# A change to a kernel

A Trainium2 kernel in raw Bass. Each change is traced through the code before it is run; then its result is given, and at the end why.

## The inputs

The reference program's inputs, by name, type and shape:

~~~text
x: float32 [4, 256, 128]
ctx_1024: float32 [4, 512, 128]
L0_attn_Wq: float32 [128, 128]
L0_attn_bq: float32 [128]
L0_attn_Wk: float32 [128, 128]
L0_attn_bk: float32 [128]
L0_attn_Wv: float32 [128, 128]
L0_attn_bv: float32 [128]
L0_attn_Wo: float32 [128, 128]
L0_attn_bo: float32 [128]
L0_xattn_Wq: float32 [128, 128]
L0_xattn_bq: float32 [128]
L0_xattn_Wk: float32 [128, 128]
L0_xattn_bk: float32 [128]
L0_xattn_Wv: float32 [128, 128]
L0_xattn_bv: float32 [128]
L0_ffn_Wr: float32 [8, 128]
L0_ffn_br: float32 [8]
L0_ffn_W1: float32 [8, 512, 128]
L0_ffn_b1: float32 [8, 512]
L0_ffn_W2: float32 [8, 128, 512]
L0_ffn_b2: float32 [8, 128]
~~~

## The kernel

This version passes the check below. Parts that the changes do not touch are left out, as marked.

~~~python
from contextlib import ExitStack
import concourse.bass as bass
from concourse import mybir
F32 = mybir.dt.float32
BF16 = mybir.dt.bfloat16
I32 = mybir.dt.int32
U32 = mybir.dt.uint32
ALU = mybir.AluOpType
ACT = mybir.ActivationFunctionType
AX = mybir.AxisListType
P = 128
B, S, D = 4, 256, 128
NT = S // P
TILES = B * NT
H = 16
DK = D // H
SK = 512
KT = SK // P
E, FF = 8, 512
FC = FF // P
PARTS = 3
STEP = 4
SHIFT = STEP * PARTS * DK
HOMES = ([(0, 3), (1, 4), (2,)], [(0,), (1,), (2,)])
STORES = [sum(len(homes) for homes in side) for side in HOMES]
PICKS = H
GROUP = 4
assert PARTS < STEP and SHIFT + PICKS <= P
VW = 32
EPS = 1e-5
DECAY = 0.25
REGION = B * S + P
ROWS = E * REGION + P
XW = D + 4
NOBODY = 1 << 20
FT = (B * S - E) // P + E
FT_OFTEN = FT - 2
FX = FT - E
EBITS, EWORD = 3, 8
RBITS, RWORD = 7, 3
FTE = -(-FX // EWORD) * EWORD
FTR = -(-FX // RWORD) * RWORD
FTP = max(FTE, FTR)
assert E <= 1 << EBITS and ROWS // P <= 1 << RBITS
ZBUF = 4
ONE2 = 0x3F803F80
TCOLS = S + 2 * E
SHUT = -1e30
CEIL = 1e30
UNITS = [(0, 0, 4), (0, 4, 4), (1, 0, 8), (0, 8, 4), (0, 12, 4), (1, 8, 8)]
NU = len(UNITS)
KBUF = 3
EBUF = 7
EARLY = 3
SORTED = 2
RESIDUAL = ("max", 2, 0)
START = [("proj", 0, 0), ("proj", 1, 0), ("rouse", 0, 0), ("ctx", 0, 0), ("ctx", 1, 0), ("ctx", 2, 0)]
LATER = [("max", 0, 0), ("max", 0, 1), ("rouse", 1, 2), ("max", 0, 2), ("rouse", 1, 2), ("max", 0, 3), ("rouse", 1, 2), ("max", 0, 4), ("rouse", 1, 2), ("shift", 0, 0), ("max", 0, 5),
         ("proj", 2, 0), ("exp", 0, 0), ("exp", 0, 1), ("exp", 0, 2), ("max", 1, 0), ("max", 1, 1),
         ("shift", 0, 1), ("pv", 0, 0), ("max", 1, 2), ("exp", 0, 3), ("exp", 0, 4), ("exp", 0, 5),
         ("shift", 1, 0), ("pv", 0, 1), ("max", 1, 3), ("max", 1, 4), ("ctx", 3, 0), ("max", 1, 5), ("exp", 1, 0),
         ("pv", 0, 2), ("pv", 0, 3), ("proj", 3, 0), ("max", 2, 0), ("max", 2, 1), ("shift", 1, 1), ("max", 2, 2),
         ("max", 2, 3), ("evac", 0, 0), ("max", 2, 4), ("shift", 2, 0), ("max", 2, 5), ("turn", 0, 0),
         ("exp", 1, 1), ("exp", 1, 2), ("exp", 1, 3), ("back", 0, 0), ("exp", 1, 4), ("exp", 1, 5), ("pv", 1, 0),
# ... lines 65 to 67 left out
         ("max", 3, 2), ("back", 1, 0), ("max", 3, 3), ("max", 3, 4), ("out", 1, 0), ("shift", 3, 0), ("pv", 2, 1),
         ("max", 3, 5), ("exp", 3, 0), ("pv", 2, 2), ("pv", 2, 3), ("norm1", 1, 0), ("evac", 2, 0), ("exp", 3, 1),
         ("shift", 3, 1), ("cross", 0, 0), ("turn", 2, 0), ("norm2", 0, 0), ("exp", 3, 2), ("x1t", 1, 0),
         ("exp", 3, 3), ("exp", 3, 4), ("q2", 1, 0), ("back", 2, 0), ("exp", 3, 5), ("pv", 3, 0), ("pv", 3, 1),
         ("relu", 1, 0), ("out", 2, 0), ("norm1", 2, 0), ("pv", 3, 2), ("x2t", 0, 0), ("pv", 3, 3), ("evac", 3, 0),
         ("cross", 1, 0), ("x1t", 2, 0), ("turn", 3, 0), ("q2", 2, 0), ("turn", 3, 1), ("route", 0, 0),
         ("back", 3, 0), ("back", 3, 1), ("out", 3, 0), ("norm2", 1, 0), ("norm1", 3, 0), ("relu", 2, 0),
         ("out", 3, 1), ("x1t", 3, 0), ("x2t", 1, 0), ("rank", 0, 0), ("norm1", 3, 1), ("cross", 2, 0), ("mark", 0, 0),
         ("q2", 3, 0), ("x1t", 3, 1), ("route", 1, 0), ("norm2", 2, 0), ("q2", 3, 1), ("perm", 0, 0), ("relu", 3, 0),
         ("rank", 1, 0), ("x2t", 2, 0), ("relu", 3, 1), ("mark", 1, 0), ("route", 2, 0), ("cross", 3, 0), ("cross", 3, 1),
         ("norm2", 3, 0), ("rank", 2, 0), ("perm", 1, 0), ("x2t", 3, 0), ("norm2", 3, 1), ("mark", 2, 0), ("route", 3, 0), ("x2t", 3, 1),
         ("route", 3, 1), ("rank", 3, 0), ("rank", 3, 1), ("perm", 2, 0),
         ("mark", 3, 0), ("mark", 3, 1), ("perm", 3, 0), ("perm", 3, 1), ("warm", 3, 2)]
def schedule():
    return START + LATER
def expert_schedule(first, past):
    out = []
    if first < SORTED:
        out = [("sorted", i, 0) for i in range(SORTED)] + [("up", 0, 0)]
        for i in range(1, SORTED):
            out += [("up", i, 0), ("down", i - 1, 0)]
        out.append(("down", SORTED - 1, 0))
        first = SORTED
    out.append(("gather", first, 0))
    for i in range(first, past + 1):
        out += [("gather", i + 1, 0), ("up", i, 0)]
        if i > first:
            out.append(("down", i - 1, 0))
    return [p for p in out if p[1] < past]
USES = {"proj": "mmm", "ctx": "mm", "max": "s", "shift": "m", "exp": "s", "back": "m", "out": "m",
        "x1t": "m", "q2": "m", "relu": "s", "cross": "m", "x2t": "m", "route": "m", "rank": "m",
        "gather": "m", "up": "s", "down": "m"}
def slots(order):
    at = {"s": 0, "m": 0}
    out = {}
    for piece in order:
        for j, ring in enumerate(USES.get(piece[0], "")):
            out[(*piece, j)] = (at[ring] % 2, at[ring] // 2)
            at[ring] += 1
    return out
def decoder_kernel(nc, xtok, xT, ctxT, wts, cols, rows, w1T, w2T, b1c, b2r, tables, out):
# ... lines 109 to 112 left out
    WQ, WK, WV, WO, XQ, XK, XV, WR = range(8)
    BQ, BK, XBQ, XBK, BV = range(5)
    BO, XBV, BR = range(3)
    q_dram = nc.dram_tensor("q_dram", [B, STORES[0], DK, H, S], BF16, kind="Internal").ap()
    k_dram = nc.dram_tensor("k_dram", [B, STORES[1], DK, H, S], BF16, kind="Internal").ap()
    sorted_dram = nc.dram_tensor("sorted_dram", [ROWS, XW], F32, kind="Internal").ap()
    with ExitStack() as ctx:
        def sb(name, shape, dt=F32):
            return ctx.enter_context(nc.sbuf_tensor(name, shape, dt))
        def psum(name, cols_):
            return ctx.enter_context(nc.psum_tensor(name, [P, cols_], F32))
        def sem(name):
            return ctx.enter_context(nc.semaphore(name))
# ... lines 126 to 135 left out
        def W(i):
            return w_sb[:, i * D:(i + 1) * D] if i < WR else w_sb[:, WR * D:WR * D + E]
        def R(i):
            return rows_sb[:, i * D:(i + 1) * D] if i < BR else rows_sb[:, BR * D:BR * D + E]
# ... lines 140 to 142 left out
        before = sb("before", [P, P], BF16)
# ... lines 144 to 180 left out
        x2 = sb("x2", [P, TILES, XW])
        x2T = sb("x2T", [P, S])
        lg = sb("lg", [P, NT, E])
        lgmax = sb("lgmax", [P, NT])
        hot = sb("hot", [P, NT, E])
        hotb = sb("hotb", [P, TILES, E], BF16)
        slotf = sb("slotf", [P, TILES])
        places = sb("places", [P, P])
        onehot = sb("onehot", [P, TILES, SORTED, P])
        regionb = sb("regionb", [1, E], BF16)
        slot32 = sb("slot32", [P, TILES], I32)
        total = sb("total", [1, E])
        more = sb("more", [1, E, E])
        ntile = sb("ntile", [1, E])
        ends = sb("ends", [1, E])
        past = sb("past", [1, FTP, E])
# ... lines 197 to 203 left out
        rword32 = sb("rword32", [1, FTR // RWORD], I32)
        room = es[:, :, :].rearrange("p k n -> p (k n)")
        w1_room = kx[:, :, :, :].rearrange("p b h t -> p (b h t)").bitcast(F32)
        w1_t = [w1_room[:, i * FF:(i + 1) * FF] for i in range(FT)]
        at = 0
        hT = [room[:, at + k * FF:at + (k + 1) * FF] for k in range(2)]
        at += 2 * FF
        xsT = [room[:, at + k * P:at + (k + 1) * P] for k in range(2)]
        at += 2 * P
        zt = [room[:, at + k * D:at + (k + 1) * D] for k in range(ZBUF)]
        at += ZBUF * D
        xres = [room[:, at + k * D:at + (k + 1) * D] for k in range(2)]
        token_room = qx[:, :, :, :].rearrange("p b h t -> p (b h t)").bitcast(F32)
        xt = [token_room[:, i * XW:(i + 1) * XW] for i in range(FT)]
        yo = [token_room[:, FT * XW + i * D:FT * XW + (i + 1) * D] for i in range(FT)]
        st = [stats[:, k, :] for k in range(2)]
        mvt = sb("mvt", [P, ZBUF, 2])
        vart = sb("vart", [P, ZBUF])
        devt = sb("devt", [P, ZBUF])
        rstdt = sb("rstdt", [P, ZBUF])
        ps_s = [psum(f"ps_s{i}", 1024) for i in range(2)]
        ps_m = [psum(f"ps_m{i}", 512) for i in range(2)]
        ps_o = psum("ps_o", 1024)
        s_full = [sem(f"s_full{i}") for i in range(2)]
        s_free = [sem(f"s_free{i}") for i in range(2)]
        m_full = [sem(f"m_full{i}") for i in range(2)]
        m_free = [sem(f"m_free{i}") for i in range(2)]
        ring = {"s": (ps_s, s_full, s_free), "m": (ps_m, m_full, m_free)}
        ld_w = sem("ld_w")
        ld_rows = sem("ld_rows")
# ... lines 234 to 262 left out
        attn_ready = sem("attn_ready")
        x1_ready = sem("x1_ready")
        x2_ready = sem("x2_ready")
        hot_ready = sem("hot_ready")
        ranked = sem("ranked")
        blanked = sem("blanked")
        marked = sem("marked")
        sorted_ready = sem("sorted_ready")
        xs_ready = sem("xs_ready")
        blank_ready = sem("blank_ready")
        placed = sem("placed")
        table_ready = sem("table_ready")
        ld_b2 = sem("ld_b2")
        ld_tab = sem("ld_tab")
        xt_full = [sem(f"xt_full{i}") for i in range(FT)]
        w1_full = [sem(f"w1_full{i}") for i in range(FT)]
        yo_ready = sem("yo_ready")
        vart_ready = sem("vart_ready")
        devt_ready = sem("devt_ready")
        done = sem("done")
        block = ctx.enter_context(nc.Block())
        def filled(eng, name, piece, j=0):
            slot, n = place[(*piece, j)]
            eng.wait_ge(ring[name][1][slot], n + 1)
            return ring[name][0][slot], ring[name][2][slot]
        def taken(eng, name, piece, j=0):
            slot, n = place[(*piece, j)]
            eng.wait_ge(ring[name][2][slot], n + 1)
        def vacant(pe, name, piece, j=0):
            slot, n = place[(*piece, j)]
            if n:
                pe.wait_ge(ring[name][2][slot], n)
            return ring[name][0][slot], ring[name][1][slot]
        def word_values(eng, words, k, bits, per_word, top):
            word = eng.value_load(words[0:1, k:k + 1], min_val=0, max_val=(1 << bits * per_word) - 1)
            return [((word >> bits * i) & ((1 << bits) - 1)).with_bounds(min_val=0, max_val=top)
                    for i in range(per_word)]
        def tile_experts(eng):
            return list(range(E)) + [e for k in range(FTE // EWORD) for e in word_values(eng, eword32, k, EBITS, EWORD, E - 1)]
        def of_expert(i, expert, n):
            return slice(expert * n, (expert + 1) * n) if i < E else bass.ds(expert * n, n)
        def tile_count(eng):
            return eng.value_load(ntiles32[0:1, 0:1], min_val=0, max_val=FX)
        def load_w1(eng, i, expert):
            eng.dma_start(w1_t[i].rearrange("p (a f) -> p a f", a=1),
                          w1T.rearrange("p (e f) -> p e f", e=E)[:, of_expert(i, expert, 1), :]).then_inc(w1_full[i], 16)
        def store(eng, b, w, i):
            for home in HOMES[w][i]:
                eng.dma_start((q_dram, k_dram)[w][b, home].rearrange("d h t -> h d t"), parts[:, b % 2, w, i, :])\
                    .then_inc(stored[b][w], 16)
        def halves(b):
            return 2 if b == 0 else 1
        def spread_rows(eng, b, w, half):
            n = H // halves(b)
            heads = slice(half * n, (half + 1) * n)
            eng.wait_ge(stored[b][w], 16 * STORES[w])
            for c in range(PARTS):
                block = c if w == 0 else 0
                eng.dma_start((qx, kx)[w][c:SHIFT:STEP, b, heads, :],
                              (q_dram, k_dram)[w][b, block:block + PARTS, :, heads, :].rearrange("i d h t -> (i d) h t"))\
                    .then_inc(spread[b][half], 16)
        span = B * SK // 2
        @block.sync
        def _(sp):
# ... lines 327 to 331 left out
            def pick_one_head(b):
                sp.dma_start(kx[SHIFT:SHIFT + PICKS, b, :, :].rearrange("r (u h) t -> r u (h t)", u=2).bitcast(F32),
                             tables[0:PICKS, NTAB:NTAB + H * S // 4].unsqueeze(1).to_broadcast([PICKS, 2, H * S // 4]))\
                    .then_inc(pick_rows[b], 16)
            for piece in order:
                kind, b, u = piece
                if kind == "proj":
# ... lines 339 to 363 left out
                    if b == 2:
                        sp.dma_start(b1_sb[:, :], b1c).then_inc(ld_ffn, 16)
                        sp.wait_ge(blank_ready, 1)
                        sp.dma_start(sorted_dram[E * REGION:, :], blank[:, :]).then_inc(blanked, 16)
                if kind == "exp" and 0 <= NU * (b - 2) + u < E:
                    e = NU * (b - 2) + u
                    filled(sp, "s", piece)
                    sp.dma_start(sorted_dram[e * REGION:(e + 1) * REGION, :].rearrange("(p n) w -> p n w", p=P),
                                 blank[:, :].unsqueeze(1).to_broadcast([P, REGION // P, XW])).then_inc(blanked, 16)
                if kind == "pv" and b == B - 1:
                    sp.wait_ge(pv_done, 4 * b + u + 1)
# ... lines 375 to 379 left out
                    if u == 3:
                        sp.dma_start(b2_sb[:, :, :].rearrange("p e d -> p (e d)"), b2r.partition_broadcast(P))\
                            .then_inc(ld_b2, 16)
            def load_tokens(i, at):
                sp.dma_start(xt[i], at).then_inc(xt_full[i], 16)
            sp.wait_ge(placed, 16 * TILES)
            for e in range(E):
                load_tokens(e, sorted_dram[e * REGION:e * REGION + P, :])
            sp.wait_ge(table_ready, 1)
            experts = tile_experts(sp)
            filled(sp, "s", ("exp", B - 1, NU - 1))
            sp.wait_ge(table_ready, 2)
            blocks = [n for k in range(FTR // RWORD) for n in word_values(sp, rword32, k, RBITS, RWORD, E * REGION // P)]
            for i in range(E, FT_OFTEN):
                load_w1(sp, i, experts[i])
# ... lines 395 to 400 left out
        def _(pool):
            pool.dma_start(cols_sb[:, :], cols).then_inc(ld_cols, 16)
            signals = {}
            def own(ins, signal=pool_done):
                signals[signal.name] = signals.get(signal.name, 0) + 1
                ins.then_inc(signal, 1)
                pool.wait_ge(signal, signals[signal.name])
# ... lines 408 to 419 left out
            for b in range(1, B):
                for x in (kx, qx):
                    own(pool.memset(x[:, b, :, :].bitcast(U32), 0), cleared_rest)
            own(pool.memset(blank[:, :], 0.0))
            own(pool.memset(blank[:, D:D + 1].bitcast(I32), NOBODY), blank_ready)
            own(pool.memset(mhalf[:, :], -0.5))
            own(pool.iota(places[:, :].bitcast(I32), pattern=[[1, P]], base=0, channel_multiplier=0))
            own(pool.tensor_copy(places[:, :], places[:, :].bitcast(I32)))
            own(pool.memset(x2[:, :, D:XW], 0.0))
            own(pool.iota(x2[:, :, D].bitcast(I32), pattern=[[P, TILES]], base=0, channel_multiplier=1))
            own(pool.memset(onesb[:, :], 1.0))
            own(pool.affine_select(out=before[:, :], in_=onesb[:, :], compare_op=ALU.is_gt, fill=0.0, base=0,
                                   pattern=[[1, P]], channel_multiplier=-1))
            pool.wait_ge(ld_tab, 32)
            own(pool.tensor_copy(regionb[:, :], region[0:1, :]), consts)
# ... lines 435 to 439 left out
            for kind, b, u in order:
# ... lines 441 to 446 left out
                if kind == "rank":
# ... lines 448 to 450 left out
                    for n in [b * NT + t for t in tiles_of(b, u)]:
                        pool.indirect_dma_start(out=sorted_dram, out_offset=bass.IndirectOffsetOnAxis(ap=slot32[:, n:n + 1], axis=0),
                                                in_=x2[:, n, :], in_offset=None).then_inc(placed, 16)
            def write_tile(i):
                pool.wait_ge(yo_ready, i + 1)
                pool.indirect_dma_start(out=out, out_offset=bass.IndirectOffsetOnAxis(
                    ap=xt[i][:, D:D + 1].bitcast(I32), axis=0), in_=yo[i], in_offset=None,
                    bounds_check=B * S - 1, oob_is_err=False).then_inc(done, 16)
            def write_tiles(first, past):
                for i in range(first, past):
                    write_tile(i)
                pool.wait_ge(done, 16 * past)
            pool.wait_ge(table_ready, 1)
            count = tile_count(pool)
# ... lines 465 to 468 left out
        def _(act):
# ... lines 470 to 473 left out
            for piece in order:
# ... lines 475 to 512 left out
                if kind == "shift":
                    mt, free = filled(act, "m", piece)
                    for g in range(H // 2 // GROUP):
                        heads = slice(u * H // 2 + g * GROUP, u * H // 2 + (g + 1) * GROUP)
                        act.activation(qx[SHIFT:SHIFT + PICKS, b, heads, :],
                                       mt[SHIFT:SHIFT + PICKS, 0:S].unsqueeze(1).to_broadcast([PICKS, GROUP, S]), ACT.Copy)\
                            .then_inc(free if g else shifted[b], 1)
                if kind == "exp":
                    sc, free = filled(act, "s", piece)
                    k = NU * b + u
                    if k >= EBUF:
                        ob, ou = divmod(k - EBUF, NU)
                        act.wait_ge(pv_done, 4 * ob + (2 if ou < 3 else 4))
                    act.activation(es[:, k % EBUF, :], sc[:, :], ACT.Exp, scale=float(DK) ** -0.5).then_inc(free, 1)
                if kind == "evac":
                    act.wait_ge(pv_done, 4 * b + 4)
# ... lines 529 to 531 left out
                    act.activation(osb[:, 2:4, :], ps_o[:, 512:1024].rearrange("p (g q) -> p g q", g=2),
                                   ACT.Copy).then_inc(osb_ready, 1)
                if kind == "back":
                    at, free = filled(act, "m", piece)
                    qs = slice(tiles_of(b, u)[0] * P, (tiles_of(b, u)[-1] + 1) * P)
                    act.activation(attnT[:, qs], at[:, qs], ACT.Identity, bias=cols_sb[:, BV:BV + 1]).then_inc(free, 1)
                if kind == "x1t":
                    at, free = filled(act, "m", piece)
                    qs = slice(tiles_of(b, u)[0] * P, (tiles_of(b, u)[-1] + 1) * P)
                    act.activation(x1T[:, qs], at[:, qs], ACT.Copy).then_inc(free, 1)
                if kind == "q2":
                    at, free = filled(act, "m", piece)
# ... lines 544 to 550 left out
                if kind == "x2t":
                    at, free = filled(act, "m", piece)
                    qs = slice(tiles_of(b, u)[0] * P, (tiles_of(b, u)[-1] + 1) * P)
                    act.activation(x2T[:, qs], at[:, qs], ACT.Copy).then_inc(free, 1)
            act.activation(first_root[:, :], zero[:, :], ACT.Sqrt)
            act.wait_ge(ld_ffn, 16 * (4 + 1))
            experts = list(range(E))
            def deviation(i):
                act.wait_ge(vart_ready, i + 1)
                act.activation(devt[:, i % ZBUF:i % ZBUF + 1], vart[:, i % ZBUF:i % ZBUF + 1], ACT.Sqrt)\
                    .then_inc(devt_ready, 1)
            def tiles(first, past):
                for piece in expert_schedule(first, past):
                    kind, i, _u = piece
                    if kind == "sorted":
                        act.wait_ge(sorted_ready, 1)
                        act.activation(xsT[i % 2], ps_o[:, 512 + i * P:512 + (i + 1) * P], ACT.Copy).then_inc(xs_ready, 1)
                    if kind == "gather":
                        if i == SORTED:
                            act.wait_ge(table_ready, 1)
                            experts.extend(tile_experts(act)[E:])
                        at, free = filled(act, "m", piece)
                        if i >= 2:
                            filled(act, "s", ("up", i - 2, 0))
                        act.activation(xsT[i % 2], at[:, 0:P], ACT.Copy).then_inc(free, 1)
                    if kind == "up":
                        if i - 2 >= first:
                            deviation(i - 2)
                        at, free = filled(act, "s", piece)
                        if i >= 2:
                            filled(act, "m", ("down", i - 2, 0))
                        for c in range(FC):
                            ins = act.activation(hT[i % 2][:, c * P:(c + 1) * P], at[:, c * P:(c + 1) * P], ACT.Relu,
                                                 bias=b1_sb[:, bass.ds(experts[i] * FC + c, 1) if i >= E else slice(i * FC + c, i * FC + c + 1)])
                        ins.then_inc(free, 1)
                for i in range(past - 2, past):
                    deviation(i)
            tiles(*spans[0])
            with act.If(tile_count(act) > FT_OFTEN - E):
                tiles(*spans[1])
        @block.tensor
        def _(pe):
            pe.wait_ge(ld_x0, 16)
            pe.wait_ge(ld_qk, 16)
            def keep_warm(times):
                for _i in range(times):
                    pe.matmul(ps_o[:, 0:512], identb[:, :], maskb[:, :, :], start=True, stop=True)
            for piece in order:
                kind, b, u = piece
                if kind == "proj":
# ... lines 601 to 603 left out
                    for w in (WQ, WK):
                        y, full = vacant(pe, "m", piece, w)
                        pe.matmul(y[:, 0:S], W(w), xTb, start=True, stop=True).then_inc(full, 1)
                    if b == 0:
                        pe.wait_ge(ld_wv, 16)
# ... lines 609 to 612 left out
                if kind == "ctx":
# ... lines 614 to 616 left out
                    k2, full = vacant(pe, "m", piece, 0)
                    pe.matmul(k2[:, :], W(XK), cT, start=True, stop=True).then_inc(full, 1)
                    v, full = vacant(pe, "m", piece, 1)
                    for t in range(KT):
# ... lines 621 to 626 left out
                if kind == "max":
                    if u == 0:
                        pe.wait_ge(pick_rows[b], 16)
                    if u == 0 or b == 0 and u == NU // 2:
                        pe.wait_ge(spread[b][u // (NU // 2) if b == 0 else 0], 32 * PARTS)
                    sc, full = vacant(pe, "s", piece)
                    t, h0, _n = max_unit(u)
# ... lines 634 to 644 left out
                if kind == "warm":
                    pe.wait_ge(attn_ready, B + 1)
                    keep_warm(u)
                if kind == "shift":
# ... lines 649 to 668 left out
                if kind == "pv":
                    pe.wait_ge(p_ready, NU * b + (3 if u < 2 else 6))
                    if u == 0:
                        taken(pe, "m", ("proj", b, 0), 2)
                        if b:
                            pe.wait_ge(attn_ready, b)
                    for kt in range(NT):
                        for j in range(4):
# ... lines 677 to 689 left out
                if kind == "back":
                    pe.wait_ge(attn_ready, b + u + 1)
                    at, full = vacant(pe, "m", piece)
                    for t in tiles_of(b, u):
# ... lines 694 to 707 left out
                if kind == "q2":
                    taken(pe, "m", ("x1t", b, u))
                    at, full = vacant(pe, "m", piece)
                    qs = slice(tiles_of(b, u)[0] * P, (tiles_of(b, u)[-1] + 1) * P)
                    pe.matmul(at[:, qs], W(XQ), x1T[:, qs], start=True, stop=True).then_inc(full, 1)
                if kind == "relu":
                    taken(pe, "m", ("q2", b, u))
# ... lines 715 to 744 left out
                if kind == "rank":
# ... lines 746 to 751 left out
                    at, full = vacant(pe, "m", piece)
                    def add(t, lhsT, rhs, start=False, stop=False):
                        return pe.matmul(at[:, t * E:(t + 1) * E], lhsT, rhs, start=start, stop=stop, skip_group_check=True)
                    last = [NT] if b * NT + ts[-1] == TILES - 1 else []
# ... lines 756 to 761 left out
                    for t in ts + last:
                        for m in range(first, min(b * NT + t, TILES - 1)):
                            add(t, onesb[:, :], hotb[:, m, :])
                        if t < NT:
                            mm = add(t, before[:, :], hotb[:, b * NT + t, :], stop=(t == (ts + last)[-1]))
                        else:
                            mm = add(t, onesb[:, :], hotb[:, TILES - 1, :], stop=True)
                    mm.then_inc(full, 1)
                if kind == "perm":
                    pe.wait_ge(marked, b + u + 1)
                    pe.wait_ge(attn_ready, B + 1)
                    for n in [b * NT + t for t in tiles_of(b, u)]:
                        for e in range(SORTED):
                            mm = pe.matmul(ps_o[:, 512 + e * P:512 + (e + 1) * P], x2[:, n, 0:D], onehot[:, n, e, :],
                                           start=(n == 0 and e == 0), stop=(n == TILES - 1), skip_group_check=True)
                    if n == TILES - 1:
                        mm.then_inc(sorted_ready, 1)
            pe.wait_ge(ld_ffn, 16 * (4 + 1))
            experts = list(range(E))
            def tiles(first, past):
                for piece in expert_schedule(first, past):
                    kind, i, _u = piece
                    if kind == "gather":
                        if i == SORTED:
                            pe.wait_ge(table_ready, 1)
                            experts.extend(tile_experts(pe)[E:])
                            keep_warm(3)
                        pe.wait_ge(xt_full[i], 16)
                        at, full = vacant(pe, "m", piece)
                        pe.transpose(at[:, 0:P], xt[i][:, 0:D], ident[:, :]).then_inc(full, 1)
                    if kind == "up":
                        pe.wait_ge(w1_full[i], 16)
                        if i < SORTED:
                            pe.wait_ge(xs_ready, i + 1)
                        else:
                            taken(pe, "m", ("gather", i, 0))
                        at, full = vacant(pe, "s", piece)
                        for c in range(FC):
                            mm = pe.matmul(at[:, c * P:(c + 1) * P], w1_t[i][:, c * P:(c + 1) * P], xsT[i % 2],
                                           start=True, stop=True)
                        mm.then_inc(full, 1)
                    if kind == "down":
                        taken(pe, "s", ("up", i, 0))
                        at, full = vacant(pe, "m", piece)
                        w2 = w2_sb[:, of_expert(i, experts[i], 1), :, :].rearrange("p a c d -> p (a c) d")
                        for c in range(FC):
                            mm = pe.matmul(at[:, 0:D], hT[i % 2][:, c * P:(c + 1) * P], w2[:, c, :],
                                           start=(c == 0), stop=(c == FC - 1))
                        mm.then_inc(full, 1)
            tiles(*spans[0])
# ... lines 812 to 814 left out
        def _(v):
            link = [0]
            def mark(ins):
                link[0] += 1
                ins.then_inc(dve, 1)
                return link[0]
            def own(ins):
                v.wait_ge(dve, mark(ins))
            def variance(k, ts):
                for t in ts:
                    ins = v.bn_stats(stats[:, t, :], z[k][:, t, :])
                own(ins)
                for t in ts:
                    ins = v.bn_aggr(mv[:, k, t, :], stats[:, t, :])
                own(ins)
                some = slice(ts[0], ts[-1] + 1)
                v.tensor_scalar(var[:, k, some], mv[:, k, some, 1], EPS, None, ALU.add).then_inc(var_ready, 1)
            def normalise(k, dst, ts, ready):
                for t in ts:
                    ins = v.tensor_scalar(dst[:, t, :], z[k][:, t, :], mv[:, k, t, 0:1], rstd[:, k, t:t + 1],
                                          ALU.subtract, ALU.mult)
                ins.then_inc(ready, 1)
# ... lines 837 to 839 left out
            for piece in order:
                kind, b, u = piece
                if kind == "proj":
# ... lines 843 to 847 left out
                    for w in range(2):
# ... lines 849 to 851 left out
                        v.scalar_tensor_tensor(out=rest[:, w, :], in0=y[:, 0:S], scalar=cols_sb[:, BQ + w:BQ + w + 1],
                                               in1=p[0], op0=ALU.add, op1=ALU.subtract).then_inc(free, 1)
                        taken(v, "m", piece, w)
                        v.tensor_copy(p[1], rest[:, w, :]).then_inc(parts_ready, 1)
                        v.wait_ge(parts_ready, 4 * b + 2 * w + 1)
                        v.tensor_tensor(p[2], rest[:, w, :], p[1], ALU.subtract).then_inc(parts_ready, 1)
                if kind == "ctx":
                    if b < EARLY:
                        v.wait_ge(ld_cols, 16)
                        k2, free = filled(v, "m", piece, 0)
                        v.tensor_scalar(k2T[:, b, :], k2[:, :], cols_sb[:, XBK:XBK + 1], None, ALU.add).then_inc(free, 1)
                    vp, free = filled(v, "m", piece, 1)
                    v.wait_ge(ld_rows, 16)
                    v.tensor_tensor(v2[:, b, :, :], vp[:, :].rearrange("p (k d) -> p k d", k=KT),
                                    R(XBV).unsqueeze(1).to_broadcast([P, KT, D]), ALU.add).then_inc(free, 1)
                if kind == "max":
                    sc, free = filled(v, "s", piece)
# ... lines 869 to 871 left out
                    if u % (NU // 2) == NU // 2 - 1:
# ... lines 873 to 879 left out
                        v.scalar_tensor_tensor(out=mparts[:, b % 2, half, :, 1, :], in0=m, scalar=-1.0, in1=mparts[:, b % 2, half, :, 0, :],
                                               op0=ALU.mult, op1=ALU.subtract).then_inc(mparts_ready, 1)
                if kind == "exp":
                    v.wait_ge(ld_tab, 32)
# ... lines 884 to 889 left out
                if kind == "turn":
# ... lines 891 to 898 left out
                    for t in ts:
                        ins = v.tensor_tensor(attn[:, t, :].rearrange("p (h d) -> p h d", h=H), o[:, t, :, 0:DK],
                                              rden[:, t, :].unsqueeze(2).to_broadcast([P, H, DK]), ALU.mult)
                        if t != ts[-1]:
                            own(ins)
                    ins.then_inc(attn_ready, 1)
                if kind == "out":
                    y, free = filled(v, "m", piece)
# ... lines 907 to 931 left out
                if kind == "norm2":
                    v.wait_ge(rstd_ready, norm_at[("cross", b, u)])
                    normalise(1, x2[:, b * NT:(b + 1) * NT, 0:D], tiles_of(b, u), x2_ready)
                if kind == "route":
# ... lines 936 to 940 left out
                    v.tensor_tensor(lg[:, some, :], at[:, 0:NT * E].rearrange("p (t e) -> p t e", t=NT)[:, some, :],
                                    R(BR).unsqueeze(1).to_broadcast([P, len(ts), E]), ALU.add).then_inc(free, 1)
                    taken(v, "m", piece)
                    own(v.tensor_reduce(lgmax[:, some], lg[:, some, :], AX.X, ALU.max))
# ... lines 945 to 952 left out
                if kind == "rank":
# ... lines 954 to 962 left out
                    else:
                        own(ins)
                    own(v.tensor_reduce(slotf[:, numbers], lg[:, some, :], AX.X, ALU.add))
                    v.tensor_copy(slot32[:, numbers], slotf[:, numbers]).then_inc(ranked, 1)
                    if numbers.stop == TILES:
                        v.tensor_copy(total[:, :], at[0:1, NT * E:(NT + 1) * E]).then_inc(free, 1)
                if kind == "mark":
                    for n in [b * NT + t for t in tiles_of(b, u)]:
                        for e in range(SORTED):
                            ins = v.tensor_scalar(onehot[:, n, e, :], places[:, :], slotf[:, n:n + 1], float(-e * REGION),
                                                  ALU.subtract, ALU.is_equal)
                    ins.then_inc(marked, 1)
            taken(v, "m", ("rank", B - 1, NT - 1))
            own(v.tensor_tensor(more[:, :, :], total[:, :].unsqueeze(2).to_broadcast([1, E, E]),
                                fills.unsqueeze(1).to_broadcast([1, E, E]), ALU.is_gt))
            own(v.tensor_reduce(ntile[:, :], more[:, :, :], AX.X, ALU.add))
            own(v.tensor_tensor(more[:, :, :], lower, ntile[:, :].unsqueeze(1).to_broadcast([1, E, E]), ALU.mult))
            own(v.tensor_reduce(ends[:, :], more[:, :, :], AX.X, ALU.add))
            own(v.tensor_tensor(past[:, :, :], ends[:, :].unsqueeze(1).to_broadcast([1, FTP, E]), number, ALU.is_lt))
            own(v.tensor_reduce(texp[:, :], past[:, :, :], AX.X, ALU.add))
# ... lines 983 to 999 left out
            def residual(i):
                v.wait_ge(xt_full[i], 16)
                return v.tensor_tensor(xres[i % 2], xt[i][:, 0:D],
                                       b2_sb[:, of_expert(i, experts[i], 1), :].rearrange("p a d -> p (a d)"), ALU.add)
            def normalise_tile(i):
                k = i % ZBUF
                v.wait_ge(devt_ready, i + 1)
                own(v.reciprocal(rstdt[:, k:k + 1], devt[:, k:k + 1]))
                v.tensor_scalar(yo[i], zt[k], mvt[:, k, 0:1], rstdt[:, k:k + 1], ALU.subtract, ALU.mult)\
                    .then_inc(yo_ready, 1)
            def tiles(first, past):
                own(residual(first))
                for piece in expert_schedule(first, past):
                    kind, i, _u = piece
                    if kind == "down":
                        for j in range(0 if first == 0 and i == SORTED else i - 1, i):
                            if j >= first and (first or i >= SORTED):
                                normalise_tile(j)
                        at, free = filled(v, "m", piece)
                        k = i % ZBUF
                        v.tensor_tensor(zt[k], at[:, 0:D], xres[i % 2], ALU.add).then_inc(free, 1)
                        taken(v, "m", piece)
                        own(v.bn_stats(st[i % 2], zt[k]))
                        own(v.bn_aggr(mvt[:, k, :], st[i % 2]))
                        v.tensor_scalar(vart[:, k:k + 1], mvt[:, k, 1:2], EPS, None, ALU.add).then_inc(vart_ready, 1)
                        if i + 1 < past:
                            own(residual(i + 1))
                normalise_tile(past - 1)
            count = tile_count(v)
            tiles(*spans[0])
            with v.If(count > FT_OFTEN - E):
                tiles(*spans[1])
NTAB = S + 3 * E + E * E + FTP * E + 2 * FTP
def shape_tables(np):
    late = np.arange(S)[None, :] - np.arange(P)[:, None]
    decay = np.where(late >= 0, np.maximum(late, 1).astype(np.float64) ** -DECAY, 0.0)
    e = np.arange(E)
    flat = [E - e, REGION * e, np.where(e > 0, P * e, NOBODY), (e[None, :] <= e[:, None]).ravel(),
            np.repeat(np.arange(FTP) + 1, E),
            1 << EBITS * (np.arange(FTP) % EWORD), 1 << RBITS * (np.arange(FTP) % RWORD)]
    flat = np.concatenate(flat)
    tables = np.concatenate([decay, np.broadcast_to(flat, (P, flat.size))], axis=1).astype(np.float32)
    pick = np.arange(P)[:, None] % (H // 2) == np.arange(H // 2)[None, :]
    pick = np.repeat(np.where(pick, ONE2, 0).astype(np.uint32), S // 2, axis=1).view(np.float32)
    return np.concatenate([tables, pick], axis=1)
def tiles_of(b, u):
    return [u] if b == B - 1 else list(range(NT))
def max_unit(u):
    half, k = divmod(u, NU // 2)
    return (0, 8 * half, 8) if k == 0 else (1, 8 * half + 4 * (k - 1), 4)
def where(kt, h):
    for k, (t, h0, n) in enumerate(UNITS):
        if t == kt and h0 <= h < h0 + n:
            return k, (h - h0) * (S - kt * P)
def kernel(**inputs):
# ... lines 1055 to 1074 left out
    for name, v in arrays.items():
        arrays[name] = np.ascontiguousarray(v)
        args.append(nc.dram_tensor(name, v.shape, mybir.dt.from_np(v.dtype), kind="ExternalInput").ap())
    args.append(nc.dram_tensor("out", (B * S, D), F32, kind="ExternalOutput").ap())
# ... lines 1079 to 1082 left out
~~~

## The check

Each version is built for the chip and then run in the instruction-level simulator with its race detector on. The run must end, and the outputs must be finite and agree with the reference within bounds. A version can fail by a data race, a semaphore race, a deadlock, NaN or inf, wrong values, a read of memory that it has not written, or a refusal by the build. The simulator fills memory that was never written with NaN and refuses most reads of bytes that still belong to an earlier tile.

## Change 1, to the kernel above

~~~diff
--- before.py
+++ after.py
@@ -52,7 +52,9 @@
 KBUF = 3
 EBUF = 7
 EARLY = 3
-SORTED = 2
+SORTED = 3
+XB = max(SORTED, 2)
+FETCHED = [0, 3, 1, 4, 2, 5, 6, 7]
 RESIDUAL = ("max", 2, 0)
 START = [("proj", 0, 0), ("proj", 1, 0), ("rouse", 0, 0), ("ctx", 0, 0), ("ctx", 1, 0), ("ctx", 2, 0)]
 LATER = [("max", 0, 0), ("max", 0, 1), ("rouse", 1, 2), ("max", 0, 2), ("rouse", 1, 2), ("max", 0, 3), ("rouse", 1, 2), ("max", 0, 4), ("rouse", 1, 2), ("shift", 0, 0), ("max", 0, 5),
@@ -72,12 +74,12 @@
          ("relu", 1, 0), ("out", 2, 0), ("norm1", 2, 0), ("pv", 3, 2), ("x2t", 0, 0), ("pv", 3, 3), ("evac", 3, 0),
          ("cross", 1, 0), ("x1t", 2, 0), ("turn", 3, 0), ("q2", 2, 0), ("turn", 3, 1), ("route", 0, 0),
          ("back", 3, 0), ("back", 3, 1), ("out", 3, 0), ("norm2", 1, 0), ("norm1", 3, 0), ("relu", 2, 0),
-         ("out", 3, 1), ("x1t", 3, 0), ("x2t", 1, 0), ("rank", 0, 0), ("norm1", 3, 1), ("cross", 2, 0), ("mark", 0, 0),
-         ("q2", 3, 0), ("x1t", 3, 1), ("route", 1, 0), ("norm2", 2, 0), ("q2", 3, 1), ("perm", 0, 0), ("relu", 3, 0),
-         ("rank", 1, 0), ("x2t", 2, 0), ("relu", 3, 1), ("mark", 1, 0), ("route", 2, 0), ("cross", 3, 0), ("cross", 3, 1),
-         ("norm2", 3, 0), ("rank", 2, 0), ("perm", 1, 0), ("x2t", 3, 0), ("norm2", 3, 1), ("mark", 2, 0), ("route", 3, 0), ("x2t", 3, 1),
-         ("route", 3, 1), ("rank", 3, 0), ("rank", 3, 1), ("perm", 2, 0),
-         ("mark", 3, 0), ("mark", 3, 1), ("perm", 3, 0), ("perm", 3, 1), ("warm", 3, 2)]
+         ("out", 3, 1), ("x1t", 3, 0), ("x2t", 1, 0), ("rank", 0, 0), ("norm1", 3, 1), ("cross", 2, 0), ("mark", 0, 0), ("mark", 0, 1),
+         ("q2", 3, 0), ("perm", 0, 0), ("x1t", 3, 1), ("route", 1, 0), ("norm2", 2, 0), ("q2", 3, 1), ("relu", 3, 0),
+         ("rank", 1, 0), ("mark", 1, 0), ("mark", 1, 1), ("x2t", 2, 0), ("relu", 3, 1), ("route", 2, 0), ("cross", 3, 0), ("cross", 3, 1),
+         ("norm2", 3, 0), ("rank", 2, 0), ("perm", 0, 1), ("perm", 1, 0), ("x2t", 3, 0), ("norm2", 3, 1), ("mark", 2, 0), ("route", 3, 0), ("x2t", 3, 1),
+         ("route", 3, 1), ("rank", 3, 0), ("rank", 3, 1),
+         ("perm", 1, 1), ("mark", 2, 1), ("mark", 3, 0), ("mark", 3, 1), ("perm", 2, 0), ("perm", 2, 1), ("perm", 3, 0), ("perm", 3, 1), ("warm", 3, 2)]
 def schedule():
     return START + LATER
 def expert_schedule(first, past):
@@ -85,10 +87,11 @@
     if first < SORTED:
         out = [("sorted", i, 0) for i in range(SORTED)] + [("up", 0, 0)]
         for i in range(1, SORTED):
-            out += [("up", i, 0), ("down", i - 1, 0)]
-        out.append(("down", SORTED - 1, 0))
+            out += [("up", i, 0), ("fall", i - 1, 0)]
         first = SORTED
-    out.append(("gather", first, 0))
+        out += [("gather", first, 0), ("fall", first - 1, 0)]
+    else:
+        out.append(("gather", first, 0))
     for i in range(first, past + 1):
         out += [("gather", i + 1, 0), ("up", i, 0)]
         if i > first:
@@ -185,8 +188,7 @@
         hot = sb("hot", [P, NT, E])
         hotb = sb("hotb", [P, TILES, E], BF16)
         slotf = sb("slotf", [P, TILES])
-        places = sb("places", [P, P])
-        onehot = sb("onehot", [P, TILES, SORTED, P])
+        places = sb("places", [P, SORTED * P])
         regionb = sb("regionb", [1, E], BF16)
         slot32 = sb("slot32", [P, TILES], I32)
         total = sb("total", [1, E])
@@ -208,14 +210,16 @@
         at = 0
         hT = [room[:, at + k * FF:at + (k + 1) * FF] for k in range(2)]
         at += 2 * FF
-        xsT = [room[:, at + k * P:at + (k + 1) * P] for k in range(2)]
-        at += 2 * P
+        xsT = [room[:, at + k * P:at + (k + 1) * P] for k in range(XB)]
+        at += XB * P
         zt = [room[:, at + k * D:at + (k + 1) * D] for k in range(ZBUF)]
         at += ZBUF * D
         xres = [room[:, at + k * D:at + (k + 1) * D] for k in range(2)]
         token_room = qx[:, :, :, :].rearrange("p b h t -> p (b h t)").bitcast(F32)
         xt = [token_room[:, i * XW:(i + 1) * XW] for i in range(FT)]
         yo = [token_room[:, FT * XW + i * D:FT * XW + (i + 1) * D] for i in range(FT)]
+        at = FT * (XW + D)
+        onehot = [token_room[:, at + n * SORTED * P:at + (n + 1) * SORTED * P] for n in range(TILES)]
         st = [stats[:, k, :] for k in range(2)]
         mvt = sb("mvt", [P, ZBUF, 2])
         vart = sb("vart", [P, ZBUF])
@@ -267,8 +271,10 @@
         ranked = sem("ranked")
         blanked = sem("blanked")
         marked = sem("marked")
+        places_ready = sem("places_ready")
         sorted_ready = sem("sorted_ready")
         xs_ready = sem("xs_ready")
+        fall_ready = sem("fall_ready")
         blank_ready = sem("blank_ready")
         placed = sem("placed")
         table_ready = sem("table_ready")
@@ -383,7 +389,7 @@
             def load_tokens(i, at):
                 sp.dma_start(xt[i], at).then_inc(xt_full[i], 16)
             sp.wait_ge(placed, 16 * TILES)
-            for e in range(E):
+            for e in FETCHED:
                 load_tokens(e, sorted_dram[e * REGION:e * REGION + P, :])
             sp.wait_ge(table_ready, 1)
             experts = tile_experts(sp)
@@ -423,8 +429,8 @@
             own(pool.memset(blank[:, :], 0.0))
             own(pool.memset(blank[:, D:D + 1].bitcast(I32), NOBODY), blank_ready)
             own(pool.memset(mhalf[:, :], -0.5))
-            own(pool.iota(places[:, :].bitcast(I32), pattern=[[1, P]], base=0, channel_multiplier=0))
-            own(pool.tensor_copy(places[:, :], places[:, :].bitcast(I32)))
+            own(pool.iota(places[:, :].bitcast(I32), pattern=[[REGION, SORTED], [1, P]], base=0, channel_multiplier=0))
+            own(pool.tensor_copy(places[:, :], places[:, :].bitcast(I32)), places_ready)
             own(pool.memset(x2[:, :, D:XW], 0.0))
             own(pool.iota(x2[:, :, D].bitcast(I32), pattern=[[P, TILES]], base=0, channel_multiplier=1))
             own(pool.memset(onesb[:, :], 1.0))
@@ -564,26 +570,27 @@
                     kind, i, _u = piece
                     if kind == "sorted":
                         act.wait_ge(sorted_ready, 1)
-                        act.activation(xsT[i % 2], ps_o[:, 512 + i * P:512 + (i + 1) * P], ACT.Copy).then_inc(xs_ready, 1)
+                        act.activation(xsT[i], ps_o[:, 512 + i * P:512 + (i + 1) * P], ACT.Copy).then_inc(xs_ready, 1)
                     if kind == "gather":
                         if i == SORTED:
                             act.wait_ge(table_ready, 1)
                             experts.extend(tile_experts(act)[E:])
                         at, free = filled(act, "m", piece)
-                        if i >= 2:
-                            filled(act, "s", ("up", i - 2, 0))
-                        act.activation(xsT[i % 2], at[:, 0:P], ACT.Copy).then_inc(free, 1)
+                        filled(act, "s", ("up", i - XB, 0))
+                        act.activation(xsT[i % XB], at[:, 0:P], ACT.Copy).then_inc(free, 1)
                     if kind == "up":
-                        if i - 2 >= first:
-                            deviation(i - 2)
+                        if i >= SORTED and i - 3 >= first:
+                            deviation(i - 3)
                         at, free = filled(act, "s", piece)
-                        if i >= 2:
+                        if i >= SORTED + 2:
                             filled(act, "m", ("down", i - 2, 0))
+                        elif i >= 2:
+                            act.wait_ge(fall_ready, i - 1)
                         for c in range(FC):
                             ins = act.activation(hT[i % 2][:, c * P:(c + 1) * P], at[:, c * P:(c + 1) * P], ACT.Relu,
                                                  bias=b1_sb[:, bass.ds(experts[i] * FC + c, 1) if i >= E else slice(i * FC + c, i * FC + c + 1)])
                         ins.then_inc(free, 1)
-                for i in range(past - 2, past):
+                for i in range(max(first, past - 3), past):
                     deviation(i)
             tiles(*spans[0])
             with act.If(tile_count(act) > FT_OFTEN - E):
@@ -768,12 +775,11 @@
                             mm = add(t, onesb[:, :], hotb[:, TILES - 1, :], stop=True)
                     mm.then_inc(full, 1)
                 if kind == "perm":
-                    pe.wait_ge(marked, b + u + 1)
-                    pe.wait_ge(attn_ready, B + 1)
-                    for n in [b * NT + t for t in tiles_of(b, u)]:
-                        for e in range(SORTED):
-                            mm = pe.matmul(ps_o[:, 512 + e * P:512 + (e + 1) * P], x2[:, n, 0:D], onehot[:, n, e, :],
-                                           start=(n == 0 and e == 0), stop=(n == TILES - 1), skip_group_check=True)
+                    n = b * NT + u
+                    pe.wait_ge(marked, n + 1)
+                    if n == 0:
+                        pe.wait_ge(attn_ready, B + 1)
+                    mm = pe.matmul(ps_o[:, 512:512 + SORTED * P], x2[:, n, 0:D], onehot[n], start=(n == 0), stop=(n == TILES - 1))
                     if n == TILES - 1:
                         mm.then_inc(sorted_ready, 1)
             pe.wait_ge(ld_ffn, 16 * (4 + 1))
@@ -785,7 +791,6 @@
                         if i == SORTED:
                             pe.wait_ge(table_ready, 1)
                             experts.extend(tile_experts(pe)[E:])
-                            keep_warm(3)
                         pe.wait_ge(xt_full[i], 16)
                         at, full = vacant(pe, "m", piece)
                         pe.transpose(at[:, 0:P], xt[i][:, 0:D], ident[:, :]).then_inc(full, 1)
@@ -797,12 +802,12 @@
                             taken(pe, "m", ("gather", i, 0))
                         at, full = vacant(pe, "s", piece)
                         for c in range(FC):
-                            mm = pe.matmul(at[:, c * P:(c + 1) * P], w1_t[i][:, c * P:(c + 1) * P], xsT[i % 2],
+                            mm = pe.matmul(at[:, c * P:(c + 1) * P], w1_t[i][:, c * P:(c + 1) * P], xsT[i % XB],
                                            start=True, stop=True)
                         mm.then_inc(full, 1)
-                    if kind == "down":
+                    if kind in ("down", "fall"):
                         taken(pe, "s", ("up", i, 0))
-                        at, full = vacant(pe, "m", piece)
+                        at, full = vacant(pe, "m", piece) if kind == "down" else (ps_o[:, i * D:(i + 1) * D], fall_ready)
                         w2 = w2_sb[:, of_expert(i, experts[i], 1), :, :].rearrange("p a c d -> p (a c) d")
                         for c in range(FC):
                             mm = pe.matmul(at[:, 0:D], hT[i % 2][:, c * P:(c + 1) * P], w2[:, c, :],
@@ -967,11 +972,10 @@
                     if numbers.stop == TILES:
                         v.tensor_copy(total[:, :], at[0:1, NT * E:(NT + 1) * E]).then_inc(free, 1)
                 if kind == "mark":
-                    for n in [b * NT + t for t in tiles_of(b, u)]:
-                        for e in range(SORTED):
-                            ins = v.tensor_scalar(onehot[:, n, e, :], places[:, :], slotf[:, n:n + 1], float(-e * REGION),
-                                                  ALU.subtract, ALU.is_equal)
-                    ins.then_inc(marked, 1)
+                    n = b * NT + u
+                    if n == 0:
+                        v.wait_ge(places_ready, 1)
+                    v.tensor_scalar(onehot[n], places[:, :], slotf[:, n:n + 1], None, ALU.is_equal).then_inc(marked, 1)
             taken(v, "m", ("rank", B - 1, NT - 1))
             own(v.tensor_tensor(more[:, :, :], total[:, :].unsqueeze(2).to_broadcast([1, E, E]),
                                 fills.unsqueeze(1).to_broadcast([1, E, E]), ALU.is_gt))
@@ -1009,16 +1013,21 @@
                     .then_inc(yo_ready, 1)
             def tiles(first, past):
                 own(residual(first))
+                normalised = first
                 for piece in expert_schedule(first, past):
                     kind, i, _u = piece
-                    if kind == "down":
-                        for j in range(0 if first == 0 and i == SORTED else i - 1, i):
-                            if j >= first and (first or i >= SORTED):
-                                normalise_tile(j)
-                        at, free = filled(v, "m", piece)
+                    if kind in ("down", "fall"):
+                        while kind == "down" and normalised < (i if i == past - 1 else i - 1):
+                            normalise_tile(normalised)
+                            normalised += 1
                         k = i % ZBUF
-                        v.tensor_tensor(zt[k], at[:, 0:D], xres[i % 2], ALU.add).then_inc(free, 1)
-                        taken(v, "m", piece)
+                        if kind == "down":
+                            at, free = filled(v, "m", piece)
+                            v.tensor_tensor(zt[k], at[:, 0:D], xres[i % 2], ALU.add).then_inc(free, 1)
+                            taken(v, "m", piece)
+                        else:
+                            v.wait_ge(fall_ready, i + 1)
+                            own(v.tensor_tensor(zt[k], ps_o[:, i * D:(i + 1) * D], xres[i % 2], ALU.add))
                         own(v.bn_stats(st[i % 2], zt[k]))
                         own(v.bn_aggr(mvt[:, k, :], st[i % 2]))
                         v.tensor_scalar(vart[:, k:k + 1], mvt[:, k, 1:2], EPS, None, ALU.add).then_inc(vart_ready, 1)
~~~

### Trace

1. The diff, in order.
 - Constants: `SORTED` 3, `XB` 3, new `FETCHED`.
 - `LATER`: mark and perm become one piece per token tile, reordered.
 - `expert_schedule`: tiles 0..2 use `fall`; gather 3 comes before fall 2.
 - SBUF: `places` [128,384]; `onehot` moves into `qx`; `xsT` has three buffers.
 - Semaphores: `places_ready`, `fall_ready` added.
 - SP: token loads in `FETCHED` order.
 - Pool: two-level iota, signalled copy.
 - ACT: new waits for xsT, hT and deviation.
 - PE: one 384-column perm matmul; `keep_warm(3)` removed; `fall` writes `ps_o[:, i*D:(i+1)*D]`.
 - DVE: one mark per tile, a `normalised` counter, a fall branch.

2. Does `onehot` fit in `qx`? A partition has 4*16*256 bf16 = 8192 fp32 words. FT = 1016//128+8 = 15, so xt and yo end at 15*260 = 3900. Eight blocks of 384 end at 6972. It fits, and xt and yo are disjoint from it.

3. Is `qx` still read when mark overwrites it? onehot[0] covers 3900..4283, in batches 1 and 2; onehot[5] covers 5820..6203 and enters batch 3 at 6144. On DVE, turn (3,1) precedes mark (0,0). Turn's entry wait is omitted, but the printed chain runs from pv's wait `p_ready, NU * b + (3 if u < 2 else 6)` through evac's `pv_done, 4 * b + 4` to `osb_ready`. By then the last exp scores have been computed, so the reads are over.

4. Are the marks right? The iota gives 1152*e + j, at most 2431, exact in fp32. Equality with slotf matches the old `places - slotf == -e*REGION`. slotf is finished by `own(v.tensor_reduce(slotf...` before mark. `places_ready` reaches 1 after the copy, and DVE waits for 1 at n = 0. The operands are fp32 in SBUF and the scalar is [P,1].

5. Do the perm counts meet? Mark order is n = 0,1,2,3,4,5,6,7, and perm order is the same. Perm n waits `marked, n + 1`: 1 first, 5 at n=4, 8 last. Perm (0,0) needs mark (0,0), which follows cross (2,0) on DVE; PE issues cross (2,0) earlier. No cycle arises. x2t precedes each perm and x2 is written by norm2 ahead of the marks.

6. Perm's PSUM: 384 fp32 columns from 512 lie inside bank 1 of ps_o. Only n=0 starts, and no other printed matmul writes bank 1 before n=7. The Trainium skill page on PSUM says a start clears the written bits of the whole bank, so a single start is what keeps all three 128-column parts accumulating. This closes.

7. xsT reuse: gather 3 writes xsT[0] and first waits `filled(act, "s", ("up", i - XB, 0))`, up 0. Gather 13 writes xsT[1] after up 10. The room total is 1024+384+512+256 = 2176 of the 7*1024 elements in es.

8. hT reuse: up 2 waits fall_ready 1, up 3 waits 2, up 4 waits 3; up 5 waits down 3. Each count names the last reader of that hT buffer.

9. Can the deviation order stall? ACT runs deviation 0 at up 3, 1 at up 4, 9 at up 12, then 10..12. DVE at down 3 normalises 0 and 1; PE issues up 4 before down 3, and deviation 1 needs only fall 1. At down 12 DVE normalises 10 and 11, whose variances come from downs 10 and 11. In the second span ACT ends with 13, 14; DVE normalises 13 at down 14. All counts match.

10. ZBUF reuse: down 4 writes zt[0] after tile 0 was normalised at down 3. `vart` 0 was read before `devt_ready` 1. xres alternates behind `own`. This also closes.

11. `FETCHED` changes order only: each load has its own `xt_full[e]`. The m ring runs g3, g4, g5, d3, g6, d4; "fall" is missing from `USES`, so it takes no slot. d4 reuses d3's bank after DVE frees it.

12. What guards ps_o for falls? Falls 0, 1, 2 write columns 0..127, 128..255, 256..383, all in bank 0 (512 fp32) and all four quadrants. `vacant` is replaced by `(ps_o[:, i*D:(i+1)*D], fall_ready)`, which waits for nothing. The bytes are disjoint and not reused by another fall, so no value is overwritten.

13. Does anything keep PE's fall 1 out of bank 0 while DVE reads fall 0? DVE reads after `v.wait_ge(fall_ready, i + 1)`, here 1. Fall 1 on PE waits only `taken(pe, "s", ("up", 1, 0))`, an ACT increment. Between the falls PE runs up 2, whose vacant slot is also freed by ACT. ACT's up 2 waits `fall_ready, 1`, a PE increment. The first deviation, which would bring DVE into the chain, comes only at up 3. DVE may also start late, since `residual(0)` waits for xt_full[0].

14. For fall 2, PE waits for ACT's up 2, xt_full[3] and the table. The table signal was given before DVE's tile loop. None follows DVE's read of fall 0 or 1. So PE writes and DVE reads in one bank are unordered. The skill's PSUM page says a TensorE write and a VectorE read in one bank and quadrant collide even at disjoint columns, and asks for semaphores by bank. The older path used an m bank and `vacant`.

15. The removed `keep_warm(3)` would have overwritten bank 0; its removal is consistent. The remaining warm precedes the falls on PE.

16. Weighing: arithmetic, capacity, counts and reuse close. The one open place is bank 0 of ps_o, falls 1 and 2 against DVE's reads of falls 0 and 1. up 2 puts a gap between falls 0 and 1, and the bytes are disjoint, so a check by bytes or by actual overlap may miss it. By bank nothing orders the pair, so a PSUM bank race is the likelier forecast, with a pass close behind.

Verdict before the run: it fails with a data race (chance of passing: 45 in 100).

### Result

The version failed with a data race.

~~~text
PsumBankConflict: PSUM bank conflict (core 0): DVE READ(ps_o) and the earlier PE WRITE(ps_o) both use PSUM bank 6, partitions 0-31, and nothing orders them: the earlier instruction is PE instruction #703 and engine DVE is only synchronized with PE instructions through #695.
Prior Instruction I-2152 :  PE Matmult out=[dt.float32@ps_o_set+128:[[1024, 128], [1, 128]]] in=[dt.float32@w2_sb_set+896:[[4096, 128], [1, 128]], dt.float32@es_set+896:[[7168, 128], [1, 128]]] start_tensor_calc=False stop_tensor_calc=True tile_size=(128, 128) tile_position=(0, 0)  update:S[fall_ready]++1
Current Instruction I-3139 : DVE TensorTensor wait:S[fall_ready]>=1 out=[dt.float32@es_set+1408:[[7168, 128], [1, 128]]] in=[dt.float32@ps_o_set:[[1024, 128], [1, 128]], dt.float32@es_set+1920:[[7168, 128], [1, 128]]] op=AluOpType.add  update:S[dve]++1
~~~

## Trying a fix

Steps 13 and 14 found this. PE instruction #703, writing at `ps_o_set+128` and incrementing `fall_ready`, is fall 1; the DVE add waiting for `fall_ready` 1 reads fall 0. Both use bank 6. DVE knows PE only through #695. PE needs a release from each DVE read.

~~~diff
--- before.py
+++ after.py
@@ -276,4 +276,5 @@
         xs_ready = sem("xs_ready")
         fall_ready = sem("fall_ready")
+        fall_free = sem("fall_free")
         blank_ready = sem("blank_ready")
         placed = sem("placed")
@@ -808,4 +809,6 @@
                     if kind in ("down", "fall"):
                         taken(pe, "s", ("up", i, 0))
+                        if kind == "fall" and i:
+                            pe.wait_ge(fall_free, i)
                         at, full = vacant(pe, "m", piece) if kind == "down" else (ps_o[:, i * D:(i + 1) * D], fall_ready)
                         w2 = w2_sb[:, of_expert(i, experts[i], 1), :, :].rearrange("p a c d -> p (a c) d")
@@ -1028,5 +1031,6 @@
                         else:
                             v.wait_ge(fall_ready, i + 1)
-                            own(v.tensor_tensor(zt[k], ps_o[:, i * D:(i + 1) * D], xres[i % 2], ALU.add))
+                            v.tensor_tensor(zt[k], ps_o[:, i * D:(i + 1) * D], xres[i % 2], ALU.add).then_inc(fall_free, 1)
+                            v.wait_ge(fall_free, i + 1)
                         own(v.bn_stats(st[i % 2], zt[k]))
                         own(v.bn_aggr(mvt[:, k, :], st[i % 2]))
~~~

Falls 1 and 2 now wait for `fall_free` 1 and 2, given by DVE's reads of falls 0 and 1. Those reads need only earlier falls and token loads, so no cycle forms. DVE's wait for i + 1 replaces `own` before `bn_stats`. No printed matmul writes bank 0 after fall 2. The remaining risk is a fault beyond the first read, in deviation order, buffer reuse or left-out lines, which the stopped run never reached. Chance of passing: 86 in 100.

The patched version passed the check.

The patched version was not run on a chip. The patch cures the fault by ordering each later fall's write after DVE's preceding read. It gives up overlap of falls 1 and 2 with those reads. The forecast's "need only earlier falls and token loads" is too narrow: `residual` also reads `b2_sb`, and DVE's table work and `tile_count(v)` come before the tile loop.

## Why change 1 failed

The rule that decides the case is on the Trainium skill's PSUM page: accesses by two engines to one bank and quadrant must be ordered, even at disjoint columns. Before the change, each down took a slot of the m ring through `vacant`, so PE wrote it again only after DVE's release, and consecutive pieces of that ring used different banks.

A chip would be harmed if the accesses overlap: the skill says the reader mostly gets wrong data and `PSUM_COLLISION` is raised. No wait makes up 2 keep them apart, and no chip run shows whether they overlap.

The trace in hindsight. The forecast was right. Steps 12 to 14 decided it, and they hold. The eight matmuls of up 2 and fall 1 account for the distance between the two PE instruction numbers in the message. Recounted: 3900 and 6972 words for `onehot`, 2431 as the largest place, 2176 elements in the room; the message's offsets 896, 1408 and 1920 agree with the layout of hT, zt and xres. Step 16's doubt whether a check by bytes would miss the pair is settled: the message reports bank 6 at disjoint columns. The run of the patched version met no second fault. Fall 2 against DVE's earlier reads was likely the same fault; no message names it, and the patch orders it too. Step 3 rests partly on left-out waits, step 6 on left-out pv lines, step 9 on the left-out `spans`, and step 14 on left-out lines for where the table signal is given.

To carry over. When a change takes matmul outputs out of a ring with a free-wait and packs several into one PSUM tensor, count columns per bank and look for a wait ordering each later PE write after the other engine's read in that bank and quadrant; disjoint columns do not order them.
